# A change to a kernel

A Trainium2 kernel in Tile for eight cores. Each change is traced through the code before it is run; then its result is given, and at the end why.

## The kernel

This version passes the check below.

~~~python
import numpy as np
import ml_dtypes
import concourse.bass as bass
import concourse.tile as tile
from concourse import mybir
from concourse.replica_groups import get_cc_xor_peer_info
BF = mybir.dt.bfloat16
F32 = mybir.dt.float32
ALU = mybir.AluOpType
AF = mybir.ActivationFunctionType
AX = mybir.AxisListType
DIL = (1, 4, 8, 12)
CH = 384
NCH = 6
HALO = 12
SPAN = 36
ALL = [list(range(8))]
ROWS = 12
def input_shard_spec():
    return {}
def _consts():
    cols, off, at = [], {}, 0
    def put(name, a):
        nonlocal at
        full = np.zeros((128, a.shape[1]), np.float32)
        full[: a.shape[0]] = a
        off[name] = at
        at += a.shape[1]
        cols.append(full)
    eye = np.eye(128, dtype=np.float32)
    put("cd", eye - 1.0 / 256)
    put("co", np.full((128, 128), -1.0 / 256, np.float32))
    put("ident", eye)
    put("ones", np.ones((128, 128), np.float32))
    put("onec", np.full((128, 2), 1.0 / 256, np.float32))
    n_early = at
    q = np.arange(96)
    for d in DIL:
        for j in (0, 2):
            s = np.zeros((96, 128), np.float32)
            for p in range(96):
                if 0 <= p + (j - 1) * d < 96:
                    s[p + (j - 1) * d, p] = 1
            put(f"sh{d}_{j}", s)
    for d in DIL:
        for m in range(3):
            for j in range(3):
                s = np.zeros((96, 128), np.float32)
                for qq in range(96):
                    p = qq - (j - 1) * d
                    if 0 <= p < 96 and (qq // d - m + 1) % 3 == j:
                        s[p, qq] = 1
                put(f"rot{d}_{m}_{j}", s)
    return np.concatenate(cols, 1).astype(ml_dtypes.bfloat16), off, n_early
def _masks():
    q = np.arange(96)
    diff = np.abs(q[:, None] - q[None, :])
    m = np.stack([(diff == 0) | (diff == d) for d in DIL], 1)
    return np.repeat(m[..., None], 12, 3).astype(ml_dtypes.bfloat16)
def kernel(tc, ins, outs):
    nc = tc.nc
    out = outs[0]
    cnp, off, n_early = _consts()
    n_const = cnp.shape[1]
    cdram = nc.inline_tensor(cnp, name="cblk")
    mdram = nc.inline_tensor(_masks(), name="cmask")
    grp = np.kron(np.eye(16), np.ones((8, 8))).astype(np.float32) / 64.0
    gdram = nc.inline_tensor(grp, name="cgrp")
    pid = nc.sync.partition_id()
    xv = ins["x"].rearrange("b (k p) h w -> p (b k) (h w)", p=128)
    own0 = pid * (ROWS * 96)
    from contextlib import ExitStack
    with ExitStack() as es:
        pers = es.enter_context(tc.tile_pool(name="pers", bufs=1))
        pa = es.enter_context(tc.tile_pool(name="pa", bufs=4, space=bass.MemoryType.PSUM))
        pb = es.enter_context(tc.tile_pool(name="pb", bufs=4, space=bass.MemoryType.PSUM))
        work = es.enter_context(tc.tile_pool(name="work", bufs=3))
        es.enter_context(tc.manual_schedule())
        def psa():
            return pa.tile([128, 512], F32, tag="pa", name="psa")
        def psm():
            return pb.tile([128, 512], F32, tag="pb", name="psm")
        def psmb():
            return pb.tile([128, 1024], BF, tag="pb", name="psmb")
        xs = pers.tile([128, 2, NCH * CH], BF, name="xs")
        ce = pers.tile([128, n_early], BF, name="ce")
        def load_x(n):
            lo, k0, src = n * CH, n // 3 * 2, bass.ds(own0 + n % 3 * CH, CH)
            if n:
                nc.sync.dma_start(out=xs[:, :, lo:lo + CH], in_=xv[:, k0:k0 + 2, src])
                return
            for k in range(2):
                nc.sync.dma_start(out=xs[:, k, lo:lo + CH], in_=xv[:, k0 + k, src])
        def base(n):
            return n // 3 * SPAN + HALO + n % 3 * 4
        rawv = pers.tile([22, 128], BF, name="rawv")
        rawr = pers.tile([8, 256], BF, name="rawr")
        grpm = pers.tile([128, 128], F32, name="grpm")
        w1 = pers.tile([128, 8, 2, 256], BF, name="w1")
        w2 = pers.tile([128, 8, 2, 256], BF, name="w2")
        b2p = pers.tile([128, 256], BF, name="b2p")
        b2r = pers.tile([8, 256], BF, name="b2r")
        vecs = pers.tile([128, 22], F32, name="vecs")
        wr = pers.tile([128, 2, 8], BF, name="wr")
        neg_half = pers.tile([128, 4], F32, name="neg_half")
        y = pers.tile([128, 2, NCH * CH], BF, name="y")
        st = [pers.tile([128, 2, 2], F32, name=f"st{n}") for n in range(2)]
        st_all = [pers.tile([128, 8, 4], F32, name=f"st_all{n}") for n in range(2)]
        bias2 = pers.tile([128, 2], F32, name="bias2")
        cb8 = pers.tile([128, 2, 2], F32, name="cb8")
        ga = pers.tile([128, 2, 2], F32, name="ga")
        gb = pers.tile([128, 2, 2], F32, name="gb")
        mw = es.enter_context(tc.tile_pool(name="mw", bufs=4))
        def ecol(name, n=128):
            return ce[:, off[name]:off[name] + n]
        ident = ecol("ident")
        class Pipe:
            def __init__(self):
                self.live = []
                self.urgent = set()
                self.newest_first = False
            def add(self, gen):
                self.live.append(gen)
                return gen
            def step(self):
                order = self.live[::-1] if self.newest_first else self.live[:]
                for g in sorted(order, key=lambda g: g not in self.urgent):
                    self.urgent.discard(g)
                    r = next(g, self)
                    if r is self:
                        self.live.remove(g)
                    elif r:
                        self.urgent.add(g)
            def finish(self, *gens):
                while any(g in self.live for g in gens):
                    self.step()
            def drain(self):
                while self.live:
                    self.step()
        warm = pers.tile([128, 1], F32, name="warm")
        def layernorm(src, eps, dst, whole=None):
            xcs = work.tile([128, 2, CH], BF, name="xcs", bufs=6)
            if whole is not None:
                xm = psm()
                for k in range(2):
                    nc.tensor.matmul(xm[:, :CH], lhsT=ecol("co"), rhs=src(k), start=(k == 0), stop=(k == 1))
                nc.vector.tensor_tensor(out=xcs[:], in0=whole, in1=xm[:, :CH].unsqueeze(1).to_broadcast([128, 2, CH]), op=ALU.add)
            else:
                for k in range(2):
                    xc = psa()
                    nc.tensor.matmul(xc[:, :CH], lhsT=ecol("cd"), rhs=src(k), start=True, stop=False)
                    nc.tensor.matmul(xc[:, :CH], lhsT=ecol("co"), rhs=src(1 - k), start=False, stop=True)
                    nc.scalar.copy(out=xcs[:, k], in_=xc[:, :CH])
            yield
            sq = work.tile([128, 2, CH], BF, name="sq")
            nc.vector.tensor_tensor(out=sq[:], in0=xcs[:], in1=xcs[:], op=ALU.mult)
            yield True
            var = psm()
            for t in range(3):
                for k in range(2):
                    nc.tensor.matmul(var[:, t:t + 1], lhsT=sq[:, k, t * 128:t * 128 + 128], rhs=ecol("onec", 1), start=(k == 0), stop=(k == 1))
            ve = work.tile([128, 3], F32, name="ve")
            nc.vector.tensor_scalar(out=ve[:], in0=var[:, 0:3], scalar1=eps, scalar2=None, op0=ALU.add)
            rs = work.tile([128, 3], BF, name="rs")
            nc.gpsimd.tensor_tensor(out=rs[:], in0=ve[:], in1=neg_half[:, 0:3], op=ALU.pow)
            yield
            bc = psm()
            for t in range(3):
                nc.tensor.matmul(bc[:, t * 128:t * 128 + 128], lhsT=rs[:, t:t + 1].to_broadcast([128, 128]), rhs=ident, start=True, stop=True)
            bcs = work.tile([128, CH], BF, name="bcs")
            nc.scalar.copy(out=bcs[:], in_=bc[:, :CH])
            yield
            nc.vector.tensor_tensor(out=dst, in0=xcs[:].rearrange("p k (r w) -> p k r w", r=4), in1=bcs[:].rearrange("p (r w) -> p r w", r=4).unsqueeze(1).to_broadcast([128, 2, 4, 96]), op=ALU.mult)
        def group_norm(b):
            gr = work.tile([128, 4], F32, name="gr")
            nc.vector.tensor_reduce(out=gr[:], in_=st_all[b][:].rearrange("p r f -> p f r"), op=ALU.add, axis=AX.X)
            gp = psm()
            nc.tensor.matmul(gp[:, 0:4], lhsT=grpm[:], rhs=cb8[:].rearrange("p o s -> p (o s)"), start=True, stop=False)
            nc.tensor.matmul(gp[:, 0:4], lhsT=grpm[:], rhs=gr[:], start=False, stop=True)
            gm = work.tile([128, 2, 2], F32, name="gm")
            nc.vector.tensor_copy(out=gm[:].rearrange("p o s -> p (o s)"), in_=gp[:, 0:4])
            gv = work.tile([128, 2], F32, name="gv")
            nc.vector.scalar_tensor_tensor(out=gv[:], in0=gm[:, :, 0], scalar=-1.0, in1=gm[:, :, 0], op0=ALU.mult, op1=ALU.mult)
            bm = work.tile([128, 2], F32, name="bm")
            nc.vector.tensor_tensor(out=bm[:], in0=vecs[:, 0:2], in1=gm[:, :, 0], op=ALU.subtract)
            nc.vector.tensor_tensor(out=gv[:], in0=gv[:], in1=gm[:, :, 1], op=ALU.add)
            nc.vector.tensor_scalar(out=gv[:], in0=gv[:], scalar1=1e-5, scalar2=None, op0=ALU.max)
            nc.gpsimd.tensor_tensor(out=gv[:], in0=gv[:], in1=neg_half[:, 0:2], op=ALU.pow)
            nc.vector.tensor_tensor(out=bm[:], in0=bm[:], in1=vecs[:, 2:4], op=ALU.mult)
            yield
            nc.vector.tensor_tensor(out=ga[:, b], in0=gv[:], in1=vecs[:, 2:4], op=ALU.mult)
            nc.vector.tensor_tensor(out=bm[:], in0=bm[:], in1=gv[:], op=ALU.mult)
            nc.vector.tensor_tensor(out=gb[:, b], in0=bm[:], in1=vecs[:, 4:6], op=ALU.add)
        S, late = {}, []
        def prepare(c):
            b = c // 3
            s = slice(c * CH, c * CH + CH)
            xr = xs[:, :, c * CH:c * CH + CH]
            t = mw.tile([128, 2, CH], BF, name="t", bufs=4)
            nc.scalar.activation(t[:, 0], y[:, 0, s], AF.Relu, bias=gb[:, b, 0:1], scale=ga[:, b, 0:1])
            nc.vector.tensor_scalar(out=t[:, 1], in0=y[:, 1, s], scalar1=ga[:, b, 1:2], scalar2=gb[:, b, 1:2], op0=ALU.mult, op1=ALU.add)
            nc.vector.tensor_scalar(out=t[:, 1], in0=t[:, 1], scalar1=0.0, scalar2=None, op0=ALU.max)
            nc.gpsimd.tensor_tensor(out=t[:], in0=t[:], in1=xr, op=ALU.add)
            for _ in range(3 if c == 2 else 2):
                yield
            tn = mw.tile([128, 2, CH], BF, name="tn", bufs=4)
            yield from layernorm(lambda k: t[:, k], 1e-5, tn[:].rearrange("p k (r w) -> p k r w", r=4), t[:])
            yield from route(c, t, tn)
        def route(c, t, tn):
            S[c] = (t, tn)
            yield
            while not late:
                yield
            lg = psm()
            for u in range(3):
                for k in range(2):
                    nc.tensor.matmul(lg[:, u * 8:u * 8 + 8], lhsT=tn[:, k, u * 128:u * 128 + 128], rhs=wr[:, k], start=(k == 0), stop=(k == 1))
            top = mw.tile([128, 3, 8], F32, name="top")
            for u in range(3):
                nc.vector.max(out=top[:, u], in_=lg[:, u * 8:u * 8 + 8])
            sm2 = mw.tile([128, 3], F32, name="sm2")
            nc.vector.tensor_tensor(out=sm2[:], in0=top[:, :, 0], in1=top[:, :, 1], op=ALU.add)
            z = mw.tile([128, 3, 8], F32, name="z")
            l3 = lg[:, 0:24].rearrange("p (u e) -> p u e", u=3)
            nc.vector.scalar_tensor_tensor(out=z[:], in0=l3, scalar=2.0, in1=sm2[:].unsqueeze(2).to_broadcast([128, 3, 8]), op0=ALU.mult, op1=ALU.subtract)
            if c < 2:
                yield
            nc.scalar.activation(z[:], z[:], AF.Tanh, scale=0.5)
            sel = mw.tile([128, 3, 8], F32, name="sel")
            nc.vector.tensor_tensor(out=sel[:], in0=l3, in1=top[:, :, 1:2].to_broadcast([128, 3, 8]), op=ALU.is_ge)
            yield
            cb = late[1][c % 2]
            nc.vector.scalar_tensor_tensor(out=cb[:, :, 0:8], in0=z[:], scalar=1.0, in1=sel[:], op0=ALU.add, op1=ALU.mult)
            yield
            ctp = psmb()
            for u in range(3):
                nc.tensor.transpose(ctp[:, u * 128:u * 128 + 128], cb[:, u], ident)
            cT = late[0].tile([128, CH], BF, name="cT", bufs=4)
            nc.scalar.activation(cT[:], ctp[:, 0:CH], AF.Copy, scale=0.5)
            cbc = late[0].tile([128, 8, CH], BF, name="cbc", bufs=2)
            nc.sync.dma_start(out=crow[c][:, :], in_=cT[0:8, :])
            for h in (0, 4)[c == 0:]:
                nc.sync.dma_start(out=cbc[:, h:h + 4], in_=crow[c][h:h + 4, :].unsqueeze(0).to_broadcast([128, 4, CH]))
            nc.gpsimd.tensor_tensor(out=t[:], in0=t[:], in1=tn[:], op=ALU.add)
            S[c] = (t, tn, cT, cbc)
        early = [prepare(0), prepare(1)]
        with ExitStack() as ces:
            conv = ces.enter_context(tc.tile_pool(name="conv", bufs=1))
            cw = ces.enter_context(tc.tile_pool(name="cw", bufs=2))
            cl = conv.tile([128, n_const - n_early], BF, name="cl")
            raws = [cw.tile([128, 8, CH], BF, tag="cat", name="raw") for _ in range(2)]
            raw36 = raws[0][0:36].rearrange("p a f -> p (a f)")[:, 0:2304]
            rawp = raws[1][:].rearrange("p a f -> p (a f)")[:, 0:2560].rearrange("p (k f) -> p k f", k=2)
            wpT = conv.tile([128, 10, 256], BF, name="wpT")
            wq = conv.tile([128, 2, 3, 128], BF, name="wq")
            xn = conv.tile([128, 2 * SPAN, 2, 96], BF, name="xn")
            xt = conv.tile([96, 2 * SPAN, 256], BF, name="xt")
            mexp = conv.tile([96, 4, 96, 12], BF, name="mexp")
            stats = conv.tile([128, 2, NCH, 6], F32, name="stats")
            nc.scalar.dma_start(out=ce[:], in_=cdram[:, 0:n_early])
            zero = conv.tile([128, CH], BF, name="zero")
            nc.vector.memset(zero[:], 0.0)
            nc.vector.memset(warm[:], 0.0)
            nc.scalar.activation(warm[:], warm[:], AF.Exp)
            ps = psm()
            for _ in range(9):
                nc.tensor.matmul(ps[:, :CH], lhsT=zero[:, 0:128], rhs=zero[:], start=True, stop=True)
            nc.gpsimd.memset(neg_half[:], -0.5)
            load_x(0)
            load_x(1)
            for n, key in enumerate("abcd"):
                nc.gpsimd.dma_start(out=raw36[9 * n:9 * n + 9, :], in_=ins["L0_conv_w_" + key].rearrange("o c i j -> o (c i j)"))
            for n in range(2, NCH):
                load_x(n)
            for n, key in enumerate(("b_proj", "gn_gamma", "gn_beta")):
                nc.sync.dma_start(out=rawv[2 * n:2 * n + 2, :], in_=ins["L0_conv_" + key].rearrange("(k p) -> k p", p=128))
            nc.sync.dma_start(out=rawv[6:22, :], in_=ins["L0_ffn_b1"].rearrange("e (k p) -> (e k) p", p=128))
            nc.sync.dma_start(out=rawr[:], in_=ins["L0_ffn_router_w"][:, :])
            nc.sync.dma_start(out=cl[:], in_=cdram[:, n_early:n_const])
            nc.sync.dma_start(out=grpm[:], in_=gdram[:, :])
            nc.sync.dma_start(out=b2r[:], in_=ins["L0_ffn_b2"][:, :])
            nc.gpsimd.memset(b2p[:], 0.0)
            nc.gpsimd.memset(wq[:], 0.0)
            def lcol(name, n=128):
                return cl[:, off[name] - n_early:off[name] - n_early + n]
            def norm(n):
                s = slice(n * CH, n * CH + CH)
                r0 = base(n)
                yield from layernorm(lambda k: xs[:, k, s], 1e-6, xn[:, r0:r0 + 4].rearrange("p r k w -> p k r w"))
                yield
                tp = psmb()
                for r in range(4):
                    for k in range(2):
                        nc.tensor.transpose(tp[0:96, (r * 2 + k) * 128:(r * 2 + k) * 128 + 128], xn[:, r0 + r, k], ident)
                dst = xt[:, r0:r0 + 4, :].rearrange("q r c -> q (r c)")
                if n % 2:
                    nc.scalar.copy(out=dst, in_=tp[0:96, :])
                else:
                    nc.vector.tensor_copy(out=dst, in_=tp[0:96, :])
            def prep_logit_weights():
                tp = psmb()
                rv = raw36.rearrange("o (k c i j) -> o k i j c", k=2, i=3, j=3)
                for k in range(2):
                    for i in range(3):
                        for jj in range(3):
                            n = (k * 3 + i) * 3 + jj
                            nc.tensor.transpose(tp[:, n * 36:n * 36 + 36], rv[:, k, i, jj, :], ident[0:36, 0:36])
                for k in range(2):
                    for i in range(3):
                        n = (k * 3 + i) * 3
                        (nc.vector.tensor_copy if k else nc.scalar.copy)(
                            out=wq[:, k, i, :].rearrange("c (d z) -> c d z", d=4)[:, :, 0:27].rearrange("c d (j o) -> c d j o", j=3),
                            in_=tp[:, n * 36:n * 36 + 108].rearrange("c (j d o) -> c d j o", j=3, d=4))
            def prep_other_weights():
                tp = psmb()
                nc.tensor.transpose(tp[:, 0:22], rawv[:, :], ident[0:22, 0:22])
                for k in range(2):
                    nc.tensor.transpose(tp[:, 32 + 8 * k:40 + 8 * k], rawr[:, k * 128:k * 128 + 128], ident[0:8, 0:8])
                nc.vector.tensor_copy(out=vecs[:], in_=tp[:, 0:22])
                nc.vector.tensor_copy(out=wr[:].rearrange("c k e -> c (k e)"), in_=tp[:, 32:48])
                nc.gpsimd.tensor_scalar(out=bias2[:], in0=vecs[:, 0:2], scalar1=2.0, scalar2=None, op0=ALU.mult)
                nc.gpsimd.tensor_scalar(out=cb8[:, :, 0], in0=vecs[:, 0:2], scalar1=8.0, scalar2=None, op0=ALU.mult)
                nc.gpsimd.tensor_tensor(out=cb8[:, :, 1], in0=vecs[:, 0:2], in1=vecs[:, 0:2], op=ALU.mult)
                nc.gpsimd.tensor_scalar(out=cb8[:, :, 1], in0=cb8[:, :, 1], scalar1=1e-5, scalar2=8.0, op0=ALU.add, op1=ALU.mult)
                nc.gpsimd.tensor_copy(out=b2p[0:8, :], in_=b2r[:])
                for n in range(3):
                    yield
                    tp = psmb()
                    m = min(4, 10 - 4 * n)
                    for z in range(m):
                        for k in range(2):
                            blk = n * 4 + z
                            nc.tensor.transpose(tp[:, (z * 2 + k) * 128:(z * 2 + k) * 128 + 128], rawp[:, k, blk * 128:blk * 128 + 128], ident)
                    nc.scalar.copy(out=wpT[:, n * 4:n * 4 + m, :].rearrange("c z o -> c (z o)"), in_=tp[:, :m * 256])
            ats = {}
            done = [False] * NCH
            def filters(*ps):
                R = 4 * len(ps)
                qt = cw.tile([96, R, 128], BF, name="qt", bufs=3)
                qss = []
                for p in ps:
                    qp = psm()
                    for i in range(3):
                        for k in range(2):
                            for n, d in enumerate(DIL):
                                a = base(p) + (i - 1) * d
                                nc.tensor.matmul(qp[32 * n:32 * n + 32, :CH].rearrange("q (r w) -> q r w", r=4), lhsT=wq[:, k, i, 32 * n:32 * n + 32], rhs=xn[:, a:a + 4, k],
                                                 start=(i == 0 and k == 0), stop=(i == 2 and k == 1), tile_position=(0, 32 * n))
                    qs = cw.tile([128, CH], BF, name="qs", bufs=6)
                    nc.scalar.copy(out=qs[:], in_=qp[:, :CH])
                    qss.append(qs)
                    yield
                for h in range(len(ps)):
                    tp = psmb()
                    for r in range(4):
                        nc.tensor.transpose(tp[0:96, r * 128:r * 128 + 128], qss[h][:, r * 96:r * 96 + 96], ident)
                    nc.scalar.copy(out=qt[:, 4 * h:4 * h + 4, :].rearrange("q r c -> q (r c)"), in_=tp[0:96, 0:512])
                yield
                lg = psm()
                lgv = lg[:, 0:36 * R].rearrange("p (d r o) -> p d r o", d=4, r=R)
                for n, d in enumerate(DIL):
                    for jj in (1, 0, 2):
                        lhsT = ident[0:96, :] if jj == 1 else lcol(f"sh{d}_{jj}")[0:96]
                        nc.tensor.matmul(lgv[:, n], lhsT=lhsT, rhs=qt[:, :, 32 * n + 9 * jj:32 * n + 9 * jj + 9], start=(jj == 1), stop=(jj == 2))
                l3 = lg[0:96, 0:36 * R].rearrange("p (a o) -> p a o", o=9)
                mx = cw.tile([96, 4 * R], F32, name="mx")
                nc.vector.tensor_reduce(out=mx[:], in_=l3, op=ALU.max, axis=AX.X)
                le = cw.tile([96, 4 * R, 9], F32, name="le")
                nc.vector.tensor_tensor(out=le[:], in0=l3, in1=mx[:].unsqueeze(2).to_broadcast([96, 4 * R, 9]), op=ALU.subtract)
                nc.scalar.activation(le[:], le[:], AF.Exp)
                yield
                sm = cw.tile([96, 4 * R], F32, name="sm")
                nc.vector.tensor_reduce(out=sm[:], in_=le[:], op=ALU.add, axis=AX.X)
                nc.vector.reciprocal(out=sm[:], in_=sm[:])
                f = cw.tile([96, 4 * R, 9], BF, name="f")
                nc.vector.tensor_tensor(out=f[:], in0=le[:], in1=sm[:].unsqueeze(2).to_broadcast([96, 4 * R, 9]), op=ALU.mult)
                for _ in range(3 if ps[0] == 4 else 1):
                    yield
                fp = psm()
                fv = f[:].rearrange("p (d r) (i j) -> p d r i j", d=4, i=3)
                for n, d in enumerate(DIL):
                    for m in range(3):
                        o0 = (n * 3 + m) * 3 * R
                        for jj in range(3):
                            nc.tensor.matmul(fp[:, o0:o0 + 3 * R].rearrange("q (r i) -> q r i", r=R), lhsT=lcol(f"rot{d}_{m}_{jj}")[0:96], rhs=fv[:, n, :, :, jj], start=(jj == 0), stop=(jj == 2))
                fs = cw.tile([96, 4, 3, 3 * R], BF, name="fs")
                nc.scalar.copy(out=fs[:].rearrange("q d m r -> q (d m r)"), in_=fp[0:96, 0:36 * R])
                for h, p in enumerate(ps):
                    while p >= 2 and not done[p - 2]:
                        yield
                    at = ats[p] = cw.tile([96, 4, 96, 12], BF, name="at", bufs=2)
                    for n, d in enumerate(DIL):
                        yield
                        nb = 96 // d
                        parts = [(0, nb // 3, 3)] + ([(nb // 3 * 3 * d, 1, nb % 3)] if nb % 3 else [])
                        for p0, na, nm in parts:
                            sl = slice(p0, p0 + na * nm * d)
                            fsl = fs[:, n, 0:nm, 12 * h:12 * h + 12]
                            if d == 1:
                                o_, m_ = (v[:, n, sl].rearrange("q (a m) r -> q a m r", m=nm) for v in (at, mexp))
                                nc.vector.tensor_tensor(out=o_, in0=m_, in1=fsl.unsqueeze(1).to_broadcast([96, na, nm, 12]), op=ALU.mult)
                            else:
                                for m in range(nm):
                                    o_, m_ = (v[:, n, sl].rearrange("q (a m b) r -> q a m b r", m=nm, b=d)[:, :, m] for v in (at, mexp))
                                    eng = nc.gpsimd if p == 0 and n == 3 and (p0 or m == 2) else nc.vector
                                    eng.tensor_tensor(out=o_, in0=m_, in1=fsl[:, m].unsqueeze(1).unsqueeze(1).to_broadcast([96, na, d, 12]), op=ALU.mult)
                    ats[p, "done"] = True
            cats = {}
            def aggregate(c, rr):
                at = ats[c]
                if rr == 0:
                    cats[c] = cw.tile([128, 8, CH], BF, tag="cat", name="cat")
                catv = cats[c][:].rearrange("c (d k) f -> c k d f", k=2)
                s = base(c) + rr
                for k in range(2):
                    ag = psa()
                    acc = ag[:, :CH].rearrange("c (d p) -> c d p", d=4)
                    nc.tensor.matmul(acc, lhsT=xt[:, s, k * 128:k * 128 + 128], rhs=at[:, :, :, rr * 3 + 1], start=True, stop=False)
                    for n, d in enumerate(DIL):
                        for i in (0, 2):
                            nc.tensor.matmul(acc[:, n], lhsT=xt[:, s + (i - 1) * d, k * 128:k * 128 + 128], rhs=at[:, n, :, rr * 3 + i],
                                             start=False, stop=(n == 3 and i == 2))
                    dst = catv[:, k, :, rr * 96:rr * 96 + 96]
                    nc.scalar.copy(out=dst, in_=acc)
            def open_first():
                at = ats[0]
                cats[0] = cw.tile([128, 8, CH], BF, tag="cat", name="cat")
                acc = {(rr, k): psa() for rr in range(2) for k in range(2)}
                for n, d in enumerate(DIL):
                    for (rr, k), ag in acc.items():
                        row = base(0) + rr
                        for i in (1, 0, 2):
                            nc.tensor.matmul(ag[:, n * 96:n * 96 + 96], lhsT=xt[:, row + (i - 1) * d, k * 128:k * 128 + 128], rhs=at[:, n, :, rr * 3 + i], start=(i == 1), stop=(i == 2))
                for (rr, k), ag in acc.items():
                    dst = cats[0][:].rearrange("c (d k) f -> c k d f", k=2)[:, k, :, rr * 96:rr * 96 + 96]
                    nc.scalar.copy(out=dst, in_=ag[:, :CH].rearrange("c (d p) -> c d p", d=4))
            def project(c, o):
                yp = psm()
                a = base(c)
                for blk in range(10):
                    rhs = xn[:, a:a + 4, blk] if blk < 2 else cats[c][:, blk - 2, :].rearrange("c (r w) -> c r w", r=4)
                    nc.tensor.matmul(yp[:, :CH].rearrange("c (r w) -> c r w", r=4), lhsT=wpT[:, blk, o * 128:o * 128 + 128], rhs=rhs, start=(blk == 0), stop=(blk == 9))
                nc.vector.bn_stats(out=stats[:, o, c, :], in_=yp[:, :CH])
                nc.scalar.copy(out=y[:, o, c * CH:c * CH + CH], in_=yp[:, :CH])
            hold = nc.dram_tensor("hold", [1, 8], BF)
            def load_experts():
                for row in (SPAN, 2 * SPAN - HALO):
                    nc.sync.dma_start(out=hold[:, :], in_=xt[0:1, row, 0:8])
                w1v = ins["L0_ffn_w1"].rearrange("e (k p) f -> p e k f", p=128)
                w2v = ins["L0_ffn_w2"].rearrange("e (k p) f -> p e k f", p=128)
                for e in range(0, 8, 2):
                    for k in range(2):
                        nc.sync.dma_start(out=w1[:, e:e + 2, k], in_=w1v[:, e:e + 2, k])
                        nc.sync.dma_start(out=w2[:, e:e + 2, k], in_=w2v[:, e:e + 2, k])
            def exchange(cc, b, give=(), take=()):
                def rows(u, row):
                    return xn[:, row:row + HALO].rearrange("p r k w -> p (r k w)") if u == 0 else xt[:, row:row + HALO].rearrange("q r c -> q (r c)")
                own = b * SPAN + HALO
                to = {1: b * SPAN, -1: own + ROWS}
                for arm in tc.SwitchCoreId([mybir.EngineType.Pool]):
                    r = arm.logical % 8
                    for u in give:
                        for step in (1, -1):
                            if 0 <= r + step < 8:
                                peer = get_cc_xor_peer_info(arm.logical, r ^ (r + step), node_id_4=arm.node_id_4)
                                cc.remote_dma(rows(u, to[step]), rows(u, own), remote_sem=cc.sems[4 * b + 2 * u + (step < 0)],
                                              pid=peer.peer_pid, routing_id=peer.peer_routing_id, dma_engine_mask=peer.peer_dma_mask)
                    for u in take:
                        for step in (1, -1):
                            if 0 <= r - step < 8:
                                back = get_cc_xor_peer_info(arm.logical - step, r ^ (r - step), node_id_4=arm.node_id_4)
                                dst = (xn if u == 0 else xt)[:, to[step]:to[step] + HALO]
                                cc.wait_inc(cc.sems[4 * b + 2 * u + (step < 0)], back.peer_dma_mask.bit_count(), acquire=[dst])
            token = conv.tile([128, 8, 2], BF, name="token")
            mine = conv.tile([128, 2], BF, name="mine")
            nc.gpsimd.memset(mine[:], 0.0)
            pipe = Pipe()
            pipe.newest_first = True
            fa, f0, f1, f2 = filters(0), filters(1), filters(2, 3), filters(4, 5)
            for arm in tc.SwitchCoreId([mybir.EngineType.DVE]):
                for b in range(2):
                    if arm.logical % 8 in (0, 7):
                        row = b * SPAN + (0 if arm.logical % 8 == 0 else HALO + ROWS)
                        nc.vector.memset(xn[:, row:row + HALO], 0.0)
                        nc.vector.memset(xt[:, row:row + HALO], 0.0)
            with tc.collective(replica_groups=ALL, shared_outs=[xn[:], xt[:], token[:]], sems=9) as hx:
                inc = hx.remote_dma_broadcast_einops(token[:], mine[:], remote_sem=hx.sems[8], repeat="R p f -> S p R f")
                for n in range(NCH):
                    pipe.add(norm(n))
                    pipe.step()
                    if n == 4:
                        prep_logit_weights()
                pipe.step()
                exchange(hx, 0, give=(0,))
                pipe.step()
                exchange(hx, 0, give=(1,))
                nc.sync.dma_start(out=hold[:, :], in_=xt[0:1, base(1), 0:8])
                nc.sync.dma_start(out=mexp[:], in_=mdram[:, :, :, :])
                nc.sync.dma_start(out=rawp, in_=ins["L0_conv_w_proj"].rearrange("(k p) c u v -> p k (c u v)", p=128))
                exchange(hx, 0, take=(0,))
                pipe.step()
                pipe.step()
                next(fa)
                pipe.drain()
                exchange(hx, 1, give=(0, 1))
                exchange(hx, 0, take=(1,))
                pipe.newest_first = False
                pow_ = prep_other_weights()
                for g in (pow_, fa, f0, fa, f0, pow_, fa, pow_, f0, fa, f1, fa, f0, fa, fa, fa):
                    next(g, None)
                exchange(hx, 1, take=(0, 1))
                hx.wait_inc(hx.sems[8], inc, acquire=[token[:]])
            next(pow_, None)
            next(f0)
            open_first()
            for g in (f0, f1, f0, f1, f0, f1, f0, f2, f2):
                next(g, None)
            load_experts()
            pipe.live = [f1, pow_]
            def send_stats(gc, b):
                inc = gc.remote_dma_broadcast_einops(st_all[b][:], st[b][:].rearrange("p o s -> p (o s)"), remote_sem=gc.sems[b], repeat="R p f -> S p R f")
                gc.wait_inc(gc.sems[b], inc, acquire=[st_all[b][:]])
            def own_stats(b, o):
                m2 = work.tile([128, 1], F32, name="m2")
                nc.vector.bn_aggr(out=st[b][:, o, :], in_=stats[:, o, 3 * b:3 * b + 3].rearrange("p c s -> p (c s)"))
                nc.vector.scalar_tensor_tensor(out=m2[:], in0=st[b][:, o, 0:1], scalar=bias2[:, o:o + 1], in1=st[b][:, o, 0:1], op0=ALU.add, op1=ALU.mult)
                nc.vector.tensor_tensor(out=st[b][:, o, 1:2], in0=st[b][:, o, 1:2], in1=m2[:], op=ALU.add)
            with tc.collective(replica_groups=ALL, shared_outs=[st_all[0][:], st_all[1][:]], sems=2) as gc:
                for c in range(NCH):
                    if c == 1:
                        pipe.add(f2)
                    while c and (c, "done") not in ats:
                        pipe.step()
                    if c == NCH - 1:
                        nc.scalar.activation(warm[:], warm[:], AF.Gelu)
                        pipe.add(early[1])
                    if c == 4:
                        pipe.finish(pipe.add(group_norm(0)))
                        pipe.add(early[0])
                    if c:
                        aggregate(c, 0)
                    pipe.step()
                    if c == 1:
                        for _ in range(3):
                            next(f1)
                    if c:
                        pipe.finish(pow_)
                        for o in range(2):
                            project(c - 1, o)
                            if c == 3:
                                own_stats(0, o)
                            pipe.step()
                        if c == 3:
                            send_stats(gc, 0)
                    for rr in range(1, 4):
                        if c or rr > 1:
                            aggregate(c, rr)
                        if rr == 3:
                            done[c] = True
                        if c or rr == 3:
                            pipe.step()
                for o in range(2):
                    project(NCH - 1, o)
                    own_stats(1, o)
                    while o not in S:
                        pipe.step()
                send_stats(gc, 1)
        moe = es.enter_context(tc.tile_pool(name="moe", bufs=1))
        lw = es.enter_context(tc.tile_pool(name="lw", bufs=3))
        comb = [moe.tile([128, 3, 128], BF, name=f"comb{n}") for n in range(2)]
        for n in range(2):
            nc.gpsimd.memset(comb[n][:], 0.0)
        late.extend((lw, comb))
        every = moe.tile([128, NCH, 2, 8, CH], BF, name="every")
        ov = out.rearrange("b (k p) h w -> p b k (h w)", p=128)
        crow = [nc.dram_tensor(f"crow{c}", [8, CH], BF) for c in range(NCH)]
        HG = {}
        def layer1(c, e):
            tn = S[c][1]
            hg = HG[c, e] = lw.tile([128, 2, CH], BF, name="hg", bufs=15)
            for ft in range(2):
                hp = psa()
                for k in range(2):
                    nc.tensor.matmul(hp[:, :CH], lhsT=w1[:, e, k, ft * 128:ft * 128 + 128], rhs=tn[:, k], start=(k == 0), stop=(k == 1))
                nc.scalar.activation(hg[:, ft], hp[:, :CH], AF.Gelu, bias=vecs[:, 6 + 2 * e + ft:7 + 2 * e + ft])
        def gate(c, e):
            hg = HG[c, e]
            if c == 0 and e < 4:
                bp = psm()
                for u in range(3):
                    nc.tensor.matmul(bp[:, u * 128:u * 128 + 128], lhsT=comb[0][:, u, e:e + 1].to_broadcast([128, 128]), rhs=ident, start=True, stop=True)
                nc.vector.scalar_tensor_tensor(out=hg[:], in0=hg[:], scalar=0.5, in1=bp[:, :CH].unsqueeze(1).to_broadcast([128, 2, CH]), op0=ALU.mult, op1=ALU.mult)
                return
            nc.vector.tensor_tensor(out=hg[:], in0=hg[:], in1=S[c][3][:, e].unsqueeze(1).to_broadcast([128, 2, CH]), op=ALU.mult)
        Y = {}
        with tc.collective(replica_groups=ALL, shared_outs=[every[:]], sems=2 * NCH + 1) as cc:
            stores, waiting, due = [], [], []
            def layer2(c, o, e, lo=0, hi=CH):
                t, tn, cT, cbc = S[c]
                if e == 0:
                    Y[c, o] = psm()
                yp = Y[c, o][:, 0:hi - lo]
                for ft in range(2):
                    nc.tensor.matmul(yp, lhsT=w2[:, e, ft, o * 128:o * 128 + 128], rhs=HG[c, e][:, ft, lo:hi], start=(e == 0 and ft == 0), stop=(e == 7 and ft == 1))
                if e == 6:
                    nc.tensor.matmul(yp, lhsT=b2p[:, o * 128:o * 128 + 128], rhs=cT[:, lo:hi], start=False, stop=False)
                    if c == NCH - 1:
                        nc.tensor.matmul(yp, lhsT=ident, rhs=t[:, o, lo:hi], start=False, stop=False)
                if e < 7:
                    return
                if c == NCH - 1:
                    nc.scalar.copy(out=every[:, c, o, 0, lo:hi], in_=yp)
                else:
                    nc.vector.tensor_tensor(out=every[:, c, o, 0], in0=yp, in1=t[:, o], op=ALU.add)
                due.append([1 if c == NCH - 1 else 2, (c, o, lo, hi)])
            sem_of = {}
            def arrival(arm, piece):
                c, o, lo, hi = piece
                inc = 0
                for q in range(1, 8):
                    back = get_cc_xor_peer_info(arm.logical + q, q, node_id_4=arm.node_id_4)
                    inc += back.peer_dma_mask.bit_count()
                cc.wait_inc(sem_of[piece], inc, acquire=[every[:, c, o, 1:8, lo:hi]])
            def send(piece):
                c, o, lo, hi = piece
                sem_of[piece] = cc.sems[len(sem_of)]
                if c < NCH - 1 and (c, o) != (NCH - 2, 1):
                    waiting.append(piece)
                    now = waiting[:-1]
                else:
                    now = waiting + [piece]
                for arm in tc.SwitchCoreId([mybir.EngineType.Pool]):
                    r = arm.logical % 8
                    if r:
                        to = get_cc_xor_peer_info(arm.logical, r, node_id_4=arm.node_id_4)
                        cc.remote_dma(every[:, c, o, r, lo:hi], every[:, c, o, 0, lo:hi], remote_sem=sem_of[piece],
                                      pid=to.peer_pid, routing_id=to.peer_routing_id, dma_engine_mask=to.peer_dma_mask)
                    else:
                        for other in now:
                            arrival(arm, other)
                for other in now:
                    if other in waiting:
                        waiting.remove(other)
                    stores.append(other)
            def flush():
                while stores:
                    c, o, lo, hi = stores.pop(0)
                    for arm in tc.SwitchCoreId([mybir.EngineType.SP]):
                        if arm.logical % 8:
                            continue
                        at = c % 3 * CH
                        dv = ov[:, c // 3, o, :].rearrange("p (r f) -> p r f", r=8)[:, :, at + lo:at + hi]
                        nc.sync.dma_start(out=dv, in_=every[:, c, o, :, lo:hi])
                for item in due:
                    item[0] -= 1
                while due and due[0][0] <= 0:
                    send(due.pop(0)[1])
            cc.wait_entry_barrier(synchronizes=[every[:]])
            pipe = Pipe()
            pipe.live = list(early)
            total = NCH * 8
            nxt = 2
            gate_at = {q: max(q, 10 + (q - 8) // 2) for q in range(8, total)}
            gate_at.update(enumerate((3, 4, 4, 5, 9, 9, 10, 10)))
            out_at = {(o, q): q + 4 + 8 * o for o in range(2) for q in range(8, total)}
            out_at.update({(0, q): n for q, n in enumerate((5, 6, 7, 8, 11, 11, 12, 12))})
            out_at.update({(1, q): n for q, n in enumerate((7, 7, 8, 9, 12, 13, 14, 15))})
            last = total - 8
            for q in range(last - 8, last):
                out_at[1, q] -= 5
            for n in range(total + 12):
                c, e = divmod(n, 8)
                if n < total:
                    while c not in S:
                        pipe.step()
                    layer1(c, e)
                if n == 5:
                    pipe.finish(pipe.add(group_norm(1)))
                if nxt < NCH and n >= 8 * nxt - 12:
                    pipe.add(prepare(nxt))
                    nxt += 1
                pipe.step()
                for q in range(total):
                    if gate_at[q] == n:
                        while len(S[q // 8]) < 4:
                            pipe.step()
                        gate(q // 8, q % 8)
                for o in range(2):
                    for q in range(total):
                        if out_at.get((o, q)) == n:
                            layer2(q // 8, o, q % 8)
                flush()
            flush()
            flush()
~~~

## The check

Each version is built for the chip and then run in the instruction-level simulator with its race detector on. The run must end, and the outputs must be finite and agree with the reference within bounds. A version can fail by a data race, a semaphore race, a deadlock, NaN or inf, wrong values, a read of memory that it has not written, or a refusal by the build. The simulator fills memory that was never written with NaN and refuses most reads of bytes that still belong to an earlier tile. Tile gives a tile its slot at its first write; tiles of one tag take their slots in the order in which the code first writes them, while other ready work may be reordered; a deadlock over slots is found when the kernel is built.

## Change 1, to the kernel above

~~~diff
--- before.py
+++ after.py
@@ -201,7 +201,7 @@
             nc.vector.tensor_scalar(out=t[:, 1], in0=y[:, 1, s], scalar1=ga[:, b, 1:2], scalar2=gb[:, b, 1:2], op0=ALU.mult, op1=ALU.add)
             nc.vector.tensor_scalar(out=t[:, 1], in0=t[:, 1], scalar1=0.0, scalar2=None, op0=ALU.max)
             nc.gpsimd.tensor_tensor(out=t[:], in0=t[:], in1=xr, op=ALU.add)
-            for _ in range(3 if c == 2 else 2):
+            for _ in range(2):
                 yield
             tn = mw.tile([128, 2, CH], BF, name="tn", bufs=4)
             yield from layernorm(lambda k: t[:, k], 1e-5, tn[:].rearrange("p k (r w) -> p k r w", r=4), t[:])
@@ -209,7 +209,7 @@
         def route(c, t, tn):
             S[c] = (t, tn)
             yield
-            while not late:
+            while len(late) < (3 if c == 2 else 2):
                 yield
             lg = psm()
             for u in range(3):
@@ -243,7 +243,7 @@
                 nc.sync.dma_start(out=cbc[:, h:h + 4], in_=crow[c][h:h + 4, :].unsqueeze(0).to_broadcast([128, 4, CH]))
             nc.gpsimd.tensor_tensor(out=t[:], in0=t[:], in1=tn[:], op=ALU.add)
             S[c] = (t, tn, cT, cbc)
-        early = [prepare(0), prepare(1)]
+        early = [prepare(0), prepare(1), prepare(2)]
         with ExitStack() as ces:
             conv = ces.enter_context(tc.tile_pool(name="conv", bufs=1))
             cw = ces.enter_context(tc.tile_pool(name="cw", bufs=2))
@@ -269,18 +269,13 @@
             load_x(0)
             load_x(1)
             for n, key in enumerate("abcd"):
-                nc.gpsimd.dma_start(out=raw36[9 * n:9 * n + 9, :], in_=ins["L0_conv_w_" + key].rearrange("o c i j -> o (c i j)"))
+                nc.scalar.dma_start(out=raw36[9 * n:9 * n + 9, :], in_=ins["L0_conv_w_" + key].rearrange("o c i j -> o (c i j)"))
             for n in range(2, NCH):
                 load_x(n)
             for n, key in enumerate(("b_proj", "gn_gamma", "gn_beta")):
                 nc.sync.dma_start(out=rawv[2 * n:2 * n + 2, :], in_=ins["L0_conv_" + key].rearrange("(k p) -> k p", p=128))
             nc.sync.dma_start(out=rawv[6:22, :], in_=ins["L0_ffn_b1"].rearrange("e (k p) -> (e k) p", p=128))
             nc.sync.dma_start(out=rawr[:], in_=ins["L0_ffn_router_w"][:, :])
-            nc.sync.dma_start(out=cl[:], in_=cdram[:, n_early:n_const])
-            nc.sync.dma_start(out=grpm[:], in_=gdram[:, :])
-            nc.sync.dma_start(out=b2r[:], in_=ins["L0_ffn_b2"][:, :])
-            nc.gpsimd.memset(b2p[:], 0.0)
-            nc.gpsimd.memset(wq[:], 0.0)
             def lcol(name, n=128):
                 return cl[:, off[name] - n_early:off[name] - n_early + n]
             def norm(n):
@@ -442,7 +437,6 @@
                     nc.tensor.matmul(yp[:, :CH].rearrange("c (r w) -> c r w", r=4), lhsT=wpT[:, blk, o * 128:o * 128 + 128], rhs=rhs, start=(blk == 0), stop=(blk == 9))
                 nc.vector.bn_stats(out=stats[:, o, c, :], in_=yp[:, :CH])
                 nc.scalar.copy(out=y[:, o, c * CH:c * CH + CH], in_=yp[:, :CH])
-            hold = nc.dram_tensor("hold", [1, 8], BF)
             def load_experts():
                 for row in (SPAN, 2 * SPAN - HALO):
                     nc.sync.dma_start(out=hold[:, :], in_=xt[0:1, row, 0:8])
@@ -452,6 +446,7 @@
                     for k in range(2):
                         nc.sync.dma_start(out=w1[:, e:e + 2, k], in_=w1v[:, e:e + 2, k])
                         nc.sync.dma_start(out=w2[:, e:e + 2, k], in_=w2v[:, e:e + 2, k])
+            hold = nc.dram_tensor("hold", [1, 8], BF)
             def exchange(cc, b, give=(), take=()):
                 def rows(u, row):
                     return xn[:, row:row + HALO].rearrange("p r k w -> p (r k w)") if u == 0 else xt[:, row:row + HALO].rearrange("q r c -> q (r c)")
@@ -477,31 +472,48 @@
             pipe = Pipe()
             pipe.newest_first = True
             fa, f0, f1, f2 = filters(0), filters(1), filters(2, 3), filters(4, 5)
-            for arm in tc.SwitchCoreId([mybir.EngineType.DVE]):
-                for b in range(2):
+            def edges(b):
+                for arm in tc.SwitchCoreId([mybir.EngineType.DVE]):
                     if arm.logical % 8 in (0, 7):
                         row = b * SPAN + (0 if arm.logical % 8 == 0 else HALO + ROWS)
                         nc.vector.memset(xn[:, row:row + HALO], 0.0)
                         nc.vector.memset(xt[:, row:row + HALO], 0.0)
+            def behind(cell):
+                nc.sync.dma_start(out=hold[:, :], in_=cell)
+            n_sh = off["rot1_0_0"] - n_early
+            n_mid = off["rot8_0_0"] - n_early
+            def load_cl(lo, hi):
+                nc.sync.dma_start(out=cl[:, lo:hi], in_=cdram[:, n_early + lo:n_early + hi])
             with tc.collective(replica_groups=ALL, shared_outs=[xn[:], xt[:], token[:]], sems=9) as hx:
                 inc = hx.remote_dma_broadcast_einops(token[:], mine[:], remote_sem=hx.sems[8], repeat="R p f -> S p R f")
+                nc.gpsimd.memset(b2p[:], 0.0)
+                nc.gpsimd.memset(wq[:], 0.0)
                 for n in range(NCH):
                     pipe.add(norm(n))
                     pipe.step()
                     if n == 4:
+                        edges(0)
                         prep_logit_weights()
+                behind(xn[0:1, base(0), 0, 0:8])
+                load_cl(0, n_sh)
+                load_cl(n_sh, n_mid)
                 pipe.step()
                 exchange(hx, 0, give=(0,))
                 pipe.step()
                 exchange(hx, 0, give=(1,))
-                nc.sync.dma_start(out=hold[:, :], in_=xt[0:1, base(1), 0:8])
-                nc.sync.dma_start(out=mexp[:], in_=mdram[:, :, :, :])
-                nc.sync.dma_start(out=rawp, in_=ins["L0_conv_w_proj"].rearrange("(k p) c u v -> p k (c u v)", p=128))
                 exchange(hx, 0, take=(0,))
                 pipe.step()
+                behind(xt[0:1, base(3), 0:8])
+                load_cl(n_mid, n_const - n_early)
+                nc.sync.dma_start(out=mexp[:], in_=mdram[:, :, :, :])
+                nc.sync.dma_start(out=grpm[:], in_=gdram[:, :])
+                nc.sync.dma_start(out=b2r[:], in_=ins["L0_ffn_b2"][:, :])
                 pipe.step()
                 next(fa)
+                edges(1)
                 pipe.drain()
+                behind(xt[0:1, base(5), 0:8])
+                nc.sync.dma_start(out=rawp, in_=ins["L0_conv_w_proj"].rearrange("(k p) c u v -> p k (c u v)", p=128))
                 exchange(hx, 1, give=(0, 1))
                 exchange(hx, 0, take=(1,))
                 pipe.newest_first = False
@@ -534,9 +546,6 @@
                     if c == NCH - 1:
                         nc.scalar.activation(warm[:], warm[:], AF.Gelu)
                         pipe.add(early[1])
-                    if c == 4:
-                        pipe.finish(pipe.add(group_norm(0)))
-                        pipe.add(early[0])
                     if c:
                         aggregate(c, 0)
                     pipe.step()
@@ -552,6 +561,11 @@
                             pipe.step()
                         if c == 3:
                             send_stats(gc, 0)
+                        if c == 4:
+                            pipe.finish(pipe.add(group_norm(0)))
+                            pipe.add(early[0])
+                        if c == 5:
+                            pipe.add(early[2])
                     for rr in range(1, 4):
                         if c or rr > 1:
                             aggregate(c, rr)
@@ -659,7 +673,7 @@
             pipe = Pipe()
             pipe.live = list(early)
             total = NCH * 8
-            nxt = 2
+            nxt = 3
             gate_at = {q: max(q, 10 + (q - 8) // 2) for q in range(8, total)}
             gate_at.update(enumerate((3, 4, 4, 5, 9, 9, 10, 10)))
             out_at = {(o, q): q + 4 + 8 * o for o in range(2) for q in range(8, total)}
@@ -674,8 +688,10 @@
                     while c not in S:
                         pipe.step()
                     layer1(c, e)
-                if n == 5:
+                if n == 9:
                     pipe.finish(pipe.add(group_norm(1)))
+                if n == 11:
+                    late.append(n)
                 if nxt < NCH and n >= 8 * nxt - 12:
                     pipe.add(prepare(nxt))
                     nxt += 1
~~~

### Trace

1. Hunks in order.
 - `prepare`: one wait trip fewer for c == 2.
 - `route`: waits on `len(late)`, 3 for c == 2, otherwise 2.
 - `early` gains `prepare(2)`.
 - The `raw36` loads move to the ACT queue. The `cl`, `grpm`, `b2r` loads and the `b2p`, `wq` memsets leave the head.
 - `hold` is defined lower.
 - The halo memsets become `edges(b)`, called inside the `hx` collective. `behind` and `load_cl` are new, and `mexp` and `rawp` load later.
 - `group_norm(0)` and `early[0]` come after `project(3)`; `early[2]` is added at c == 5.
 - `nxt = 3`, `group_norm(1)` at n == 9, `late.append(n)` at n == 11.

2. `route`, first question: can `len(late)` hang anything? `late.extend((lw, comb))` makes it 2, so c = 0, 1 and 3 to 5 proceed. c = 2 proceeds after n == 11. The loop `while c not in S` at n = 16 needs only `S[c] = (t, tn)`, set before the wait. The loop `while len(S[q // 8]) < 4` first asks for c = 2 at q = 16, with gate_at = max(16, 14) = 16. From the step at n = 11, c = 2 does `lg` to `sel`, then `cb` at 12, then `ctp`, `cT`, `cbc` at 13. Length 4 is reached before 16. The indices `late[0]` and `late[1]` are unmoved by the append.

3. `comb[0]` is shared by c = 0 and c = 2. `gate(0, e<4)` reads it at n = 3, 4, 4, 5, and c = 2 writes it at n = 12, later in the code, so those reads keep c = 0's values. `cbc` has bufs=2, so c = 2 takes over c = 0's slot. The last readers of `cbc` 0 are the gates for e = 4..7 at n = 9, 9, 10, 10, all written before 13. That is the purpose of the threshold 11.

4. Slots of `t` and `tn` (4 each): t0, t1, t2 are live from the conv phase, and t3 comes at n = 12. t4 comes at n = 20 and needs t0, last read by `layer2(0,1,7)` at n = 15. t5 at n = 28 needs t1, whose last read is out_at (1,15) = 27. In `work`, `sq`, `rs` and `bcs` have 3 slots, each consumed one step after its write, with at most three `prepare` generators running; `xcs` has 6. At n = 11 the `pb` tiles are Y[0,0], Y[0,1] and `lg`, three of four, and for c = 2 no yield keeps `lg` alive. No slot cycle.

5. Data of `prepare(2)`: it reads `y` columns 768..1151, written by `project(2, o)` at c = 3, and `ga[:, 0]`, `gb[:, 0]`, written by `group_norm(0)` at c = 4 after `send_stats(gc, 0)` at c = 3. It is added at c = 5. `group_norm(1)` at n = 9 runs through `finish`; its first reader is `prepare(3)` at n = 12, since 8*3-12 = 12. Written first in both cases.

6. `f2` loses some steps before `aggregate(4, 0)`. Is `at` ready? `while c and (c, "done") not in ats: pipe.step()` still supplies them. `at` 5 waits for `done[3]`, set at the end of c = 3. `finish(group_norm(0))` depends on that generator alone, which has one yield.

7. `raw36` on ACT: the DMA engine page of the Trainium skill allows a casting DMA only from GpSimd. Does this load cast? Its input's dtype is not printed. Its sibling `L0_conv_w_proj` goes into the BF `rawp` from sync, as do `x` and the biases, so bf16 inputs are what the printed lines support; the same dtype for this one weight is a small residual. The rows are contiguous runs of 2304. The reader is `prep_logit_weights` at n == 4, later in the code.

8. `wq` memset: on Pool inside `hx`, before the loop, and its partial overwrite comes at n == 4. `b2p` is zeroed before `prep_other_weights` copies rows 0..7. `b2r`, `grpm`, `rawp` and `mexp` are all written before `prep_other_weights`, `group_norm` and the `mexp` products. Columns of `wq` outside 0:27 stay zero.

9. `cl` pieces: sh blocks 8*128 = 1024 = n_sh. rot1 and rot4 add 18*128, so n_mid = 3328. The end is 1024 + 36*128 = 5632 = n_const - n_early. The three ranges tile it exactly. The `lcol` readers are beyond the first yield of `fa`, and every `load_cl` precedes `next(fa)`.

10. `behind` cells: after the loop norm(n) has had 6-n steps. The xn write is step 5 and the xt write is step 6. `xn[base(0)]` was emitted at n = 4. After the third further step norm(3) has 9-3 = 6, so `xt[base(3)]` exists. After `drain`, norm(5) is complete, so `xt[base(5)]` exists. Each cell is [1, 8], matching `hold`. SP blocks on these, but all `load_x` were issued first and norm needs nothing queued behind them. `load_experts` sees `hold` assigned before its call.

11. `edges` inside the collective: could a memset collide with a remote write into a shared tile? Core 0 clears rows b*36..b*36+11. Incoming rows there come with step 1 from core r-1, excluded by `0 <= r + step < 8` at the sender. Core 7 clears b*36+24..b*36+35, which only a step -1 sender r = 8 would fill. Disjoint on every core.

12. Are edge halos read before they are zeroed? `edges(0)` is at n == 4, before `next(fa)`, which reads b = 0 rows 0 to 27. `edges(1)` precedes `f1` (chunk 3, rows 36 up) and the row 36 read in `load_experts`. `xn` and `xt` are then first written inside `hx`; `token` is already a shared output with no earlier write. Owned rows sent by `exchange` start at `own`, apart from the memsets. A SwitchCoreId block in a collective already occurs in `exchange`, on Pool; here it is on DVE.

13. Deadlock across cores: Pool's `take=(0,)` follows step 8-n, where norm(5) has had 3 steps, so every `pow` of norm precedes it. The peers' gives rest on their norms. `give` for b = 1 follows `drain`, in the same order on all cores.

14. Weighing: no step left a fault. The riskiest new access is c = 2 overwriting `comb[0]` and the `cbc` slot, closed by `if n == 11: late.append(n)` after the last gates at n = 5 and 10. Next comes the halo memset inside `hx`, closed by the sender's range test. The unseen dtype on the ACT load and the DVE switch inside the collective leave a little doubt. The forecast is a pass.

Verdict before the run: it passes the check (chance of passing: 84 in 100).

### Result

The version passed the check.

## Why change 1 passed

A near version read memory that it had not written, or went out of bounds:

~~~text
concourse.bass_interp.WorkerFailure: Worker process crashed during simulation: 1 (exit code 1), 2 (exit code 1), 3 (exit code 1), 4 (exit code 1), 5 (exit code 1), 6 (exit code 1), 7 (exit code 1), 8 (exit code 1)
Worker 1 raised RuntimeError: Attempt to read data for sbuf tensor xt_147 (id: 34) accessed memory that's uninitialized
(The other workers' errors are in this exception's `raised`, and on stderr.)
~~~

From that version to this one:

~~~diff
--- before.py
+++ after.py
@@ -509,10 +509,10 @@
                 nc.sync.dma_start(out=grpm[:], in_=gdram[:, :])
                 nc.sync.dma_start(out=b2r[:], in_=ins["L0_ffn_b2"][:, :])
-                behind(xt[0:1, base(5), 0:8])
-                nc.sync.dma_start(out=rawp, in_=ins["L0_conv_w_proj"].rearrange("(k p) c u v -> p k (c u v)", p=128))
                 pipe.step()
                 next(fa)
                 edges(1)
                 pipe.drain()
+                behind(xt[0:1, base(5), 0:8])
+                nc.sync.dma_start(out=rawp, in_=ins["L0_conv_w_proj"].rearrange("(k p) c u v -> p k (c u v)", p=128))
                 exchange(hx, 1, give=(0, 1))
                 exchange(hx, 0, take=(1,))
~~~

The easiest break is the ordering read `behind(xt[0:1, base(5), 0:8])`. It is a real DMA from `xt` into `hold`, and row base(5) = 36 + 12 + 8 = 56 has to be written before it.

Only `norm(5)` writes rows 56 to 59. The generator makes five yields (four in `layernorm`, one after it), and its `xt` copy comes in its sixth step. It takes step 1 in the loop at n = 5, steps 2 and 3 around the `give` exchanges and step 4 after `take=(0,)`. Step 5 is the `pipe.step()` before `next(fa)`, and step 6 falls in `pipe.drain()`. In the passing version `behind` stands after that drain.

The near version placed it before the fifth step, when `norm(5)` had done four. `edges(1)` could not have filled the row, since it clears only 36 to 47 or 60 to 71. Its message, "sbuf tensor xt_147 ... accessed memory that's uninitialized", names `xt`. Row 56 is the one: only the `behind` line and the `rawp` load moved, and of the two only `behind` reads `xt`. The check's own rule decides: a DMA such as `behind`'s may not read SBUF memory never written. Tile orders a read only behind writes already traced.

The sister read of `base(3)` holds because `norm(3)` has had 3 + 3 = 6 steps there.

On a chip. No chip run of this version is shown, and a pass in the simulator leaves that open.

The trace in hindsight. The forecast was right. Step 10 decided it: it counts the generator's steps, puts the `xt` write in step 6, and notes that `xt[base(5)]` exists after `drain`, the order that the near version lacked. Step 14 named the `comb[0]` and `cbc` reuse as riskiest instead; that was a choice of emphasis, and its counts hold.

Step 13 leans on a false premise, though its counts hold. It sets every `pow` before `take=(0,)` as if that were a wait that holds Pool. By default `cc.wait_inc` only declares that a semaphore will gain a count: it executes nothing, and this core's later reads and writes of the `acquire=` buffers wait for it. The marker itself would not have held a `pow` written after it, so the order that the step checks was likely not needed for the pass. Step 7 rested on an input dtype that is not printed; the build's acceptance settles that the ACT-queue load is allowed in this check. The pass also settles, for the simulator, the doubt about a DVE switch inside the collective.

To carry over. When a dummy DMA read is used to hold a queue behind a generator's output, count that generator's steps up to the read. The write of the exact row it reads must already have been issued.
